# A change to a kernel

A Trainium2 kernel in raw Bass for eight cores. Each change is traced through the code before it is run; then its result is given, and at the end why.

## The inputs

From the reference program:

~~~python
kernel_name = 'mk_sandwich_d1_jaxref_2048_6850a5'
def setup_inputs(seed: int = 0):
    np.random.seed(seed)
    _w = jnp.asarray
    def _L0_attn_setup():
        import jax, jax.numpy as jnp
        import numpy as np
        HEADS = 16
        key = jax.random.key(seed)
        ks = jax.random.split(key, 5)
        B, T, D = (2, 2048, 2048)
        s = 0.02
        return {'x': jax.random.normal(ks[0], (B, T, D), dtype=jnp.float32), 'Wq': jax.random.normal(ks[1], (D, D), dtype=jnp.float32) * s, 'Wk': jax.random.normal(ks[2], (D, D), dtype=jnp.float32) * s, 'Wv': jax.random.normal(ks[3], (D, D), dtype=jnp.float32) * s, 'Wo': jax.random.normal(ks[4], (D, D), dtype=jnp.float32) * s}
    _L0_attn_in = _L0_attn_setup()
    def _L0_ffn_setup():
        import jax, jax.numpy as jnp
        import numpy as np
        D_MODEL = 2048
        D_EXPERT = 8192
        EPS = 1e-08
        def ternary_quant(w):
            scale = jnp.mean(jnp.abs(w)) + EPS
            q = jnp.clip(jnp.round(w / scale), -1.0, 1.0) * scale
            return w + jax.lax.stop_gradient(q - w)
        key = jax.random.key(seed)
        k_x, k_up, k_gate, k_down = jax.random.split(key, 4)
        std_in = 1.0 / np.sqrt(D_MODEL)
        std_exp = 1.0 / np.sqrt(D_EXPERT)
        return {'x': jax.random.normal(k_x, (4, 2048, D_MODEL), dtype=jnp.float32), 'W_up': jax.random.normal(k_up, (D_EXPERT, D_MODEL), dtype=jnp.float32) * std_in, 'W_gate': jax.random.normal(k_gate, (D_EXPERT, D_MODEL), dtype=jnp.float32) * std_in, 'W_down': jax.random.normal(k_down, (D_MODEL, D_EXPERT), dtype=jnp.float32) * std_exp}
    _L0_ffn_in = _L0_ffn_setup()
    _d = {
        "L0_attn_x": _L0_attn_in["x"],
        "L0_attn_Wq": _L0_attn_in["Wq"],
        "L0_attn_Wk": _L0_attn_in["Wk"],
        "L0_attn_Wv": _L0_attn_in["Wv"],
        "L0_attn_Wo": _L0_attn_in["Wo"],
        "L0_ffn_W_up": _L0_ffn_in["W_up"],
        "L0_ffn_W_gate": _L0_ffn_in["W_gate"],
        "L0_ffn_W_down": _L0_ffn_in["W_down"],
    }
    _x0 = _d["L0_attn_x"]
    _d["L0_attn_x"] = jax.random.normal(jax.random.fold_in(jax.random.key(seed), 1), (4, 2048, 2048), dtype=_x0.dtype)
    del _x0
    return _d
~~~

## The kernel

This version passes the check below. Parts that the changes do not touch are left out, as marked.

~~~python
import math
import numpy as np
import ml_dtypes
import concourse.bass as bass
import concourse.mybir as mybir
F32 = mybir.dt.float32
BF16 = mybir.dt.bfloat16
AF = mybir.ActivationFunctionType
ALU = mybir.AluOpType
AX = mybir.AxisListType
BF = ml_dtypes.bfloat16
class Par:
    def __init__(self, T=2048, D=2048, E=8192, B=4, NG=2, SUPER=8):
        self.T, self.D, self.E, self.B = T, D, E, B
        self.H = D // 128
        self.TT = T // 128
        self.QT = self.TT // 2
        self.TQ = T // 2
        self.DC = D // 128
        self.EC = E // 128
# ... lines 21 to 23 left out
        self.SUPER = min(SUPER, self.EC)
        assert self.EC % self.SUPER == 0
        self.NSUP = self.EC // self.SUPER
# ... lines 27 to 39 left out
def core_consts(par: Par, parity: int):
    TT, TQ = par.TT, par.TQ
# ... lines 42 to 50 left out
    for c in range(TT):
        if par.n_c[c] == 0:
            continue
        last = par.prefix(parity, c)[-1]
# ... lines 55 to 66 left out
    return dict(masks=masks.astype(BF), Gmat=G.astype(BF),
                counts=counts.astype(BF), Umat=U.astype(BF),
                ident=np.eye(128, dtype=np.float32))
def host_layouts(par, Wq, Wk, Wv, Wo, Wup, Wgate, Wdown):
    DC, EC, D = par.DC, par.EC, par.D
    def colmajor(Wm):
        a = Wm.reshape(DC, 128, DC, 128)
        return np.ascontiguousarray(a.transpose(2, 1, 0, 3)).reshape(DC, 128, D)
# ... lines 75 to 91 stand in the diff
    WkL = nc.dram_tensor("WkL", [DC, 128, D], F32, kind="ExternalInput").ap()
    WvR = nc.dram_tensor("WvR", [DC, 128, D], F32, kind="ExternalInput").ap()
    WoR = nc.dram_tensor("WoR", [DC, 128, D], F32, kind="ExternalInput").ap()
    UpL = nc.dram_tensor("UpL", [EC, 128, D], F32, kind="ExternalInput").ap()
    GateL = nc.dram_tensor("GateL", [EC, 128, D], F32, kind="ExternalInput").ap()
    DownR = nc.dram_tensor("DownR", [EC, 128, D], F32, kind="ExternalInput").ap()
    masks_in = nc.dram_tensor("masks", [TT, 128, 128], BF16, kind="ExternalInput").ap()
    G_in = nc.dram_tensor("Gmat", [TT, TQ], BF16, kind="ExternalInput").ap()
# ... lines 100 to 102 left out
    out_d = nc.dram_tensor("out", [TQ, D], F32, kind="ExternalOutput").ap()
    x1_spill = nc.dram_tensor("x1_spill", [TQ, D], F32, kind="Internal").ap()
    den_spill = nc.dram_tensor("den_spill", [H, TQ], F32, kind="Internal").ap()
    def at(handle, name, shape, dt, delta=0):
        addr = nc.lookup_mloc(handle).addr + delta
        return nc.alloc_sbuf_tensor_at(name, list(shape), dt, offset=addr).ap()
# ... lines 109 to 138 stand in the diff
    def sb(name, shape, dt=F32):
# ... lines 140 to 159 stand in the diff
    rstd = [sb(f"rstd{i}", (128, 1)) for i in range(3)]
    sc_misc = sb("sc_misc", (1, 8), F32)
    s_up = sb("s_up", (128, 8), F32)
    s_gate = sb("s_gate", (128, 8), F32)
    s_down = sb("s_down", (128, 8), F32)
    epsd = sb("epsd", (128, 1), F32)
    epsb = sb("epsb", (128, 1), F32)
    epsp = sb("epsp", (128, 1), F32)
    issq = sb("issq", (128, 1), F32)
    R01 = nc.alloc_psum_tensor("R01", [128, 2048], F32).ap()
    R23 = nc.alloc_psum_tensor("R23", [128, 2048], F32).ap()
    psS = [R01[:, 0:1024], R01[:, 1024:2048]]
    psOH, psDen = R23[:, 0:1024], R23[:, 1024:2048]
# ... lines 173 to 179 stand in the diff
    hq_Tv = hq_T.rearrange("p (c t) -> p c t", c=DC)
    h2_Tv = h2_T.rearrange("p (c t) -> p c t", c=DC)
    S = nc.alloc_semaphore
    c_in = S("c_in")
    c_v, c_a = S("c_v"), S("c_a")
    l1_x, l1_y = [S(f"l1_x{i}") for i in range(3)], [S(f"l1_y{i}") for i in range(3)]
    l1_st, l1_mv, l1_ln, l1_rs = S("l1_st"), S("l1_mv"), S("l1_ln"), S("l1_rs")
    l1_nm, l1_xn, l1_tr = S("l1_nm"), S("l1_xn"), S("l1_tr")
# ... lines 188 to 198 left out
    sv, sp = S("sv"), S("sp")
    wo_in = [S("wo_in0"), S("wo_in1")]
    wm, we = S("wm"), S("we")
    x2_x, x2_y = [S(f"x2_x{i}") for i in range(3)], [S(f"x2_y{i}") for i in range(3)]
    x2_s, x2_t = [S(f"x2_s{i}") for i in range(3)], [S(f"x2_t{i}") for i in range(3)]
    a_st, a_mv, a_ln, a_rs, a_nm, a_xn, a_x1 = [S("a_" + n) for n in ("st", "mv", "ln", "rs", "nm", "xn", "x1")]
    b_st, b_mv, b_ln, b_rs, b_nm, b_xn, b_tr = [S("b_" + n) for n in ("st", "mv", "ln", "rs", "nm", "xn", "tr")]
# ... lines 206 to 217 stand in the diff
        return 2 * nb + tb
    def pj_k(gi, hh, tb):
        return 2 * DC + 24 * gi + 4 * hh + tb
    def pj_v(gi, st):
# ... lines 222 to 227 stand in the diff
        ec, wi = divmod(i, 3)
        return wi, ec, absP[:, wi * 72 + ec:wi * 72 + ec + 1]
    def abs_q(nb):
        return [2 * nb, 2 * nb + 1]
    def abs_k(gi, hh):
# ... lines 233 to 236 left out
    with nc.Block() as blk:
        @blk.sync
        def _(sy):
            for i in range(NT1):
                if i >= 3:
                    sy.wait_ge(l1_tr, 4 * (i - 2))
                sy.dma_start(out=xt[i % 3][:, 0:hD], in_=x1_src(i)[:, 0:hD]).then_inc(l1_x[i % 3], 16)
            for i in range(NABS):
                wi, ec, _ = abs_of(i)
                if i < 2:
                    sy.wait_ge(l1_tr, 4 * (NT1 - 2 + i))
                else:
                    sy.wait_ge(ab_f[i % 2], i // 2)
                src = (UpL, GateL, DownR)[wi]
                sy.dma_start(out=xt[i % 2], in_=src[ec]).then_inc(ab_x[i % 2], 16)
            for h in range(H):
                sy.wait_ge(ds, 16 * (h + 1))
                if h >= 2:
                    sy.wait_ge(bc, h - 1)
                sy.dma_start(out=den_r[h % 2], in_=den_spill[h:h + 1, :]).then_inc(dr[h % 2], 16)
            def ld2(qk):
                if qk < 2:
                    sy.wait_ge(ab_f[qk], NABS // 2)
                elif qk == 2:
                    sy.wait_ge(wm, 4 * DC)
                else:
                    sy.wait_ge(b_tr, 4 * (qk - 2))
                sy.dma_start(out=xt[qk % 3][:, 0:hD],
                             in_=xq[qk * 128:(qk + 1) * 128, 0:hD]).then_inc(x2_x[qk % 3], 16)
            ld2(0)
            ld2(1)
            for qk in range(QT):
                if qk + 2 < QT:
                    ld2(qk + 2)
                sy.wait_ge(a_x1, qk + 1)
                sy.dma_start(out=x1_spill[qk * 128:(qk + 1) * 128, 0:hD],
                             in_=xt[qk % 3][:, 0:hD]).then_inc(x2_s[qk % 3], 16)
# ... lines 274 to 304 stand in the diff
                        in_=masks_in.rearrange("c p n -> p c n")).then_inc(c_in, 16)
            g.dma_start(out=G_b[:, :], in_=G_in[:, :]).then_inc(c_in, 16)
            g.dma_start(out=counts_b[:, :], in_=counts_in[:, :]).then_inc(c_in, 16)
            g.dma_start(out=U_b.rearrange("p (c n) -> p c n", c=TT),
                        in_=U_in.rearrange("c p n -> p c n")).then_inc(c_in, 16)
            g.dma_start(out=ident_b[:, :], in_=ident_in[:, :]).then_inc(c_in, 16)
            for i in range(NT1):
                if i >= 3:
                    g.wait_ge(l1_tr, 4 * (i - 2))
                g.dma_start(out=xt[i % 3][:, hD:D], in_=x1_src(i)[:, hD:D]).then_inc(l1_y[i % 3], 16)
            def ld_w(src, pair):
                g.dma_start(out=wpair[pair][0], in_=src[:, 0:hD]).then_inc(w_in[pair], 16)
                g.dma_start(out=wpair[pair][1], in_=src[:, hD:D]).then_inc(w_in[pair], 16)
# ... lines 318 to 342 left out
            for db in range(4):
                for dc in range(DC):
                    j = db * DC + dc
                    if j >= 2:
                        g.wait_ge(wm, j - 1)
                    g.dma_start(out=wos[j % 2][:, 0:512],
                                in_=WoR[dc][:, db * 512:(db + 1) * 512]).then_inc(wo_in[j % 2], 16)
            def ld2(qk):
                if qk < 2:
                    g.wait_ge(ab_f[qk], NABS // 2)
                elif qk == 2:
                    g.wait_ge(wm, 4 * DC)
                else:
                    g.wait_ge(b_tr, 4 * (qk - 2))
                g.dma_start(out=xt[qk % 3][:, hD:D],
                            in_=xq[qk * 128:(qk + 1) * 128, hD:D]).then_inc(x2_y[qk % 3], 16)
            ld2(0)
            ld2(1)
            for qk in range(QT):
                if qk + 2 < QT:
                    ld2(qk + 2)
# ... lines 364 to 405 stand in the diff
            v.memset(epsp[:, :], 1.0).then_inc(c_v, 1)
            for k, add in enumerate((D24, -1.0, -D24)):
                v.wait_ge(c_v, k + 1)
                v.tensor_single_scalar(epsp[:, :], epsp[:, :], add, ALU.add).then_inc(c_v, 1)
            for buf, val in ((ones128, 1.0), (onesrow, 1.0), (onescol, 1.0),
                             (epsb, 1e-5), (issq, float(T))):
                v.memset(buf[:, :], val).then_inc(c_v, 1)
            v.wait_ge(c_v, 8)
            v.tensor_single_scalar(epsb[:, :], epsb[:, :], 2.526212491824791e-13, ALU.add).then_inc(c_v, 1)
            def st1(i):
# ... lines 416 to 425 left out
                v.bn_aggr(mv[i % 3][:, :], stats[:, 0:24]).then_inc(l1_mv, 1)
# ... lines 427 to 491 left out
            def step(ins):
                nonlocal n_sv
                ins.then_inc(sv, 1)
                n_sv += 1
                v.wait_ge(sv, n_sv)
# ... lines 497 to 515 left out
            step(v.tensor_single_scalar(sc_misc[:, 0:3], sc_misc[:, 0:3], p.QEPS, ALU.add))
            v.wait_ge(sp, 2)
            for buf, col in ((s_up, 0), (s_gate, 1), (s_down, 2)):
                s_ps = psS[1][:, col:col + 1]
                for dst, mul in ((0, -1.0), (1, 0.5), (2, -0.5)):
                    step(v.tensor_single_scalar(buf[:, dst:dst + 1], s_ps, mul, ALU.mult))
                step(v.tensor_single_scalar(buf[:, 3:4], s_ps, epsp[:, 0:1], ALU.mult))
# ... lines 523 to 529 stand in the diff
                v.wait_ge(wm, DC * (db + 1))
                for qk in range(QT):
                    v.tensor_copy(attn_out[:, qk * D + db * 512:qk * D + (db + 1) * 512], bank[qk]).then_inc(we, 1)
            def ao(qk):
                return attn_out[:, qk * D:(qk + 1) * D]
            def st_a(qk):
# ... lines 536 to 539 left out
                v.wait_ge(we, 4 * QT)
                for c in range(4):
                    b = v.bn_stats(stats[:, c * 6:c * 6 + 6], ao(qk)[:, c * 512:(c + 1) * 512])
                b.then_inc(a_st, 1)
                v.wait_ge(a_st, qk + 1)
                if qk >= 3:
                    v.wait_ge(b_ln, qk - 2)
                v.bn_aggr(mv[qk % 3][:, :], stats[:, 0:24]).then_inc(a_mv, 1)
            st_a(0)
            for qk in range(QT):
                r = qk % 3
                v.wait_ge(a_rs, qk + 1)
                v.wait_ge(a_mv, qk + 1)
                if qk >= 3:
                    v.wait_ge(b_xn, qk - 2)
                v.tensor_scalar(nmr[r][:, :], mv[r][:, 0:1], -1.0, rstd[r][:, 0:1],
                                ALU.mult, ALU.mult).then_inc(a_nm, 1)
# ... lines 557 to 559 left out
                v.tensor_add(xt[r], xt[r], ao(qk)).then_inc(a_x1, 1)
# ... lines 561 to 563 left out
                v.wait_ge(a_mv, min(qk + 2, QT))
# ... lines 565 to 568 left out
                v.bn_aggr(mv[r][:, :], stats[:, 0:24]).then_inc(b_mv, 1)
                v.wait_ge(b_rs, qk + 1)
                v.wait_ge(b_mv, qk + 1)
                v.tensor_scalar(nmr[r][:, :], mv[r][:, 0:1], -1.0, rstd[r][:, 0:1],
                                ALU.mult, ALU.mult).then_inc(b_nm, 1)
                for grp in (0, 2):
                    v.wait_ge(b_tr, 4 * qk + grp + 1)
                    v.tensor_copy(h2_Tv[:, grp * 4:grp * 4 + 4, qk * 128:(qk + 1) * 128],
                                  psTr[0].rearrange("p (j t) -> p j t", j=4)).then_inc(b_ev[0], 1)
            def add_signs(ec):
                for s, dst in enumerate((tUp[ec % 2][:, 0:hD], tUp[ec % 2][:, hD:D],
# ... lines 580 to 643 stand in the diff
                v.wait_ge(f_rs, qk + 1)
                v.wait_ge(f_mv, qk + 1)
                if qk >= 3:
                    v.wait_ge(f_xn, qk - 2)
                v.tensor_scalar(nmr[r][:, :], mv[r][:, 0:1], -1.0, rstd[r][:, 0:1],
# ... lines 649 to 658 stand in the diff
            s.activation(issq[:, :], issq[:, :], AF.Ln).then_inc(c_a, 1)
            s.wait_ge(c_a, 1)
            s.activation(issq[:, :], issq[:, :], AF.Exp, scale=-0.5).then_inc(c_a, 1)
            def rs1(i):
                r = rstd[i % 3]
# ... lines 664 to 666 left out
                s.activation(r[:, :], mv[i % 3][:, 1:2], AF.Ln, bias=epsb[:, 0:1]).then_inc(l1_ln, 1)
                s.wait_ge(l1_ln, i + 1)
                s.activation(r[:, :], r[:, :], AF.Exp, scale=-0.5).then_inc(l1_rs, 1)
            s.wait_ge(c_v, 10)
            rs1(0)
            for i in range(NT1):
                s.wait_ge(l1_nm, i + 1)
                s.wait_ge(l1_rs, i + 1)
                s.activation(xt[i % 3], xt[i % 3], AF.Identity, bias=nmr[i % 3][:, 0:1],
                             scale=rstd[i % 3][:, 0:1]).then_inc(l1_xn, 1)
# ... lines 677 to 684 left out
            def absum(tiles):
                for i in tiles:
                    wi, ec, col = abs_of(i)
                    if wi == 2:
                        s.wait_ge(ab_x[i % 2], 16 * (i // 2 + 1))
                        s.activation(xt[i % 2], xt[i % 2], AF.Abs, accum_out=col).then_inc(ab_f[i % 2], 1)
            for nb in range(DC):
                absum(abs_q(nb))
            for gi in range(NGRP):
                for hh in range(NG):
                    absum(abs_k(gi, hh))
                for hh in range(NG):
                    h = gi * NG + hh
                    for c in range(TT):
# ... lines 699 to 703 left out
                        s.activation(strip[c % 2][:, 0:cols], psS[c % 2][:, 0:cols], AF.Exp).then_inc(sx, 1)
# ... lines 705 to 708 left out
                    s.activation(den_f[:, :], den_f[:, :], AF.Exp, scale=-1.0).then_inc(di, 1)
            def rs(n, of_mv, of_ln, of_rs, rot, bias):
                s.wait_ge(of_mv, n + 1)
                s.activation(rstd[rot][:, :], mv[rot][:, 1:2], AF.Ln, bias=bias).then_inc(of_ln, 1)
                s.wait_ge(of_ln, n + 1)
# ... lines 714 to 719 stand in the diff
                s.wait_ge(a_nm, qk + 1)
                s.wait_ge(a_rs, qk + 1)
                s.activation(ao(qk), ao(qk), AF.Identity, bias=nmr[r][:, 0:1],
                             scale=rstd[r][:, 0:1]).then_inc(a_xn, 1)
                if qk + 1 < QT:
# ... lines 725 to 731 left out
                s.wait_ge(x2_t[r], 16 * (qk // 3 + 1))
                s.activation(xt[r], xt[r], AF.Identity, bias=nmr[r][:, 0:1],
                             scale=rstd[r][:, 0:1]).then_inc(b_xn, 1)
                for grp in (1, 3):
# ... lines 736 to 774 stand in the diff
                        s.wait_ge(f_nm, qk - 1)
                    rs(qk + 1, f_mv, f_ln, f_rs, (qk + 1) % 3, epsd[:, 0:1])
        @blk.tensor
        def _(t):
            t.wait_ge(c_in, 80)
            for i in range(NT1):
                t.wait_ge(l1_xn, i + 1)
                for grp in range(4):
                    half = grp % 2
                    used = 2 * i + grp // 2
                    if used:
                        t.wait_ge(l1_ev[half], used)
                    for j in range(4):
                        dc = grp * 4 + j
                        ins = t.transpose(psTr[half][:, j * 128:(j + 1) * 128],
                                          xt[i % 3][:, dc * 128:(dc + 1) * 128], ident_b[:, :])
                    ins.then_inc(l1_tr, 1)
# ... lines 792 to 794 left out
            def proj(n, rhs, tb, pair):
                if n >= 8:
                    t.wait_ge(ev, n - 7)
                for dc in range(DC):
                    wsl = wpair[pair][dc // 8]
                    ins = t.matmul(bank[n % 8], wsl[:, (dc % 8) * 128:(dc % 8 + 1) * 128],
# ... lines 801 to 807 left out
            for gi in range(NGRP):
# ... lines 809 to 817 left out
                for st in range(TT):
                    n = pj_v(gi, st)
                    t.wait_ge(ev, n - 7)
                    for dc in range(DC):
                        ins = t.matmul(bank[n % 8][:, 0:gw], h_Tv[:, dc, st * 128:(st + 1) * 128],
# ... lines 823 to 826 left out
                for c in range(TT):
                    ins = t.matmul(psDen[0:TT, 0:gw], U_b[:, c * TT:(c + 1) * TT],
# ... lines 829 to 831 left out
                for hh in range(NG):
# ... lines 833 to 846 left out
                    for c in range(TT):
# ... lines 848 to 857 left out
                        for qb in range((cols + 511) // 512):
                            wdt = min(512, cols - qb * 512)
                            ins = t.matmul(psDen[:, qb * 512:qb * 512 + wdt], ones128[:, :],
# ... lines 861 to 864 left out
                        for qb in range((cols + 511) // 512):
                            wdt = min(512, cols - qb * 512)
                            ins = t.matmul(psOH[:, qb * 512:qb * 512 + wdt],
# ... lines 868 to 871 left out
                    for qb in range(2):
                        ins = t.matmul(psOH[:, qb * 512:(qb + 1) * 512],
# ... lines 874 to 879 left out
            for h in range(H):
# ... lines 881 to 883 left out
                for qb in range(2):
                    ins = t.matmul((psDen, psOH)[h % 2][:, qb * 512:(qb + 1) * 512], onesrow[0:1, :],
# ... lines 886 to 891 left out
            t.matmul(psS[0][0:1, 0:6], onescol[:, :], ap6, start=True, stop=True,
                     skip_group_check=True).then_inc(sp, 1)
            t.wait_ge(sv, 18)
            t.matmul(psS[1][:, 0:3], onesrow[0:1, :], sc_misc[0:1, 0:3], start=True, stop=True,
                     skip_group_check=True).then_inc(sp, 1)
            t.wait_ge(om, H)
            t.wait_ge(sv, 42)
            for db in range(4):
                for dc in range(DC):
                    j = db * DC + dc
                    t.wait_ge(wo_in[j % 2], 16 * (j // 2 + 1))
                    for qk in range(QT):
                        if dc == 0 and db > 0:
                            t.wait_ge(we, QT * (db - 1) + qk + 1)
                        ins = t.matmul(bank[qk], outheads[:, dc * TQ + qk * 128:dc * TQ + (qk + 1) * 128],
                                       wos[j % 2][:, 0:512], start=(dc == 0), stop=(dc == DC - 1),
                                       skip_group_check=True)
                    ins.then_inc(wm, 1)
            t.wait_ge(we, 4 * QT)
            for qk in range(QT):
                t.wait_ge(b_xn, qk + 1)
                for grp in range(4):
                    half = grp % 2
                    used = 2 * qk + grp // 2
                    if used:
                        t.wait_ge(b_ev[half], used)
                    for j in range(4):
                        dc = grp * 4 + j
                        ins = t.transpose(psTr[half][:, j * 128:(j + 1) * 128],
                                          xt[qk % 3][:, dc * 128:(dc + 1) * 128], ident_b[:, :])
# ... lines 922 to 955 stand in the diff
    WqL, WkL, WvR, WoR, UpL, GateL, DownR = lay
    consts = [core_consts(par, parity) for parity in (0, 1)]
    in_maps, perms = [], []
    for core in range(2 * par.B):
        b, parity = core // 2, core % 2
        own = par.owned[parity]
        perm = np.concatenate([np.arange(g * 128, (g + 1) * 128) for g in own])
        perms.append(perm)
        cc = consts[parity]
        in_maps.append(dict(
            xs=x[b], xq=np.ascontiguousarray(x[b][perm]),
            WqL=WqL, WkL=WkL, WvR=WvR, WoR=WoR,
            UpL=UpL, GateL=GateL, DownR=DownR,
# ... lines 969 to 990 left out
~~~

## The check

Each version is built for the chip and then run in the instruction-level simulator with its race detector on. The run must end, and the outputs must be finite and agree with the reference within bounds. A version can fail by a data race, a semaphore race, a deadlock, NaN or inf, wrong values, a read of memory that it has not written, or a refusal by the build. The simulator fills memory that was never written with NaN and refuses most reads of bytes that still belong to an earlier tile. The race detector takes semaphore waits and drains, with what follows from them, as order. Queue order serves between TensorE's matmuls and transposes, except in the row-tile case below; on another engine it does not order a compute instruction's write after an earlier compute instruction's read, whatever the distance. It also counts as data races, when nothing orders them, two engines on one PSUM bank and 32-partition quadrant, reads included; two matmuls from different row tiles of one tiling mode into one bank and quadrant; and two Pool instructions in which different Q7 cores both read or both write the same 16 partitions, the cores being counted from each operand's start partition. A wait on an engine's compute instruction covers its earlier compute instructions. Most reads of SBUF or PSUM bytes last written under another tensor's name are refused, padding included.

## Change 1, to the kernel above

~~~diff
--- before.py
+++ after.py
@@ -75,17 +75,22 @@
     def up_tiles(Wm):
         a = Wm.reshape(EC, 128, DC, 128)
         return np.ascontiguousarray(a.transpose(0, 3, 2, 1)).reshape(EC, 128, D)
+    def down_slabs(Wm):
+        a = np.ascontiguousarray(Wm.T).reshape(EC // 4, 4, 128, 4, D // 4)
+        return np.ascontiguousarray(a.transpose(3, 0, 2, 1, 4)).reshape(EC, 128, D)
     return (colmajor(Wq), colmajor(Wk),
             np.ascontiguousarray(Wv.reshape(DC, 128, D)),
             np.ascontiguousarray(Wo.reshape(DC, 128, D)),
             up_tiles(Wup), up_tiles(Wgate),
-            np.ascontiguousarray(np.ascontiguousarray(Wdown.T).reshape(EC, 128, D)))
+            down_slabs(Wdown))
 def build_program(p: Par):
     nc = bass.Bass("TRN2", target_bir_lowering=False)
     D, T, TQ, TT, QT, DC, EC = p.D, p.T, p.TQ, p.TT, p.QT, p.DC, p.EC
     H, NG, NGRP, SUPER, NSUP = p.H, p.NG, p.NGRP, p.SUPER, p.NSUP
     hD = D // 2
     gw = NG * 128
+    NGR = EC // 2
+    LASTG, LASTQ = 3, 8
     xs = nc.dram_tensor("xs", [T, D], F32, kind="ExternalInput").ap()
     xq = nc.dram_tensor("xq", [TQ, D], F32, kind="ExternalInput").ap()
     WqL = nc.dram_tensor("WqL", [DC, 128, D], F32, kind="ExternalInput").ap()
@@ -109,30 +114,28 @@
     arena_a_h = nc.alloc_sbuf_tensor("arena_a", [128, DC * T], BF16)
     h_T = arena_a_h.ap()
     attn_out = at(arena_a_h, "attn_out", (128, QT * D), F32)
-    down_acc = at(arena_a_h, "down_acc", (128, QT * D), F32)
-    arena_b = nc.alloc_sbuf_tensor("arena_b", [128, DC * TQ], BF16).ap()
-    hq_T = outheads = ternDown = arena_b
-    arena_c = nc.alloc_sbuf_tensor("arena_c", [128, H * TQ], BF16).ap()
-    Qb = h2_T = arena_c
+    x1f = [at(arena_a_h, f"x1f{i}", (128, D), F32, delta=4 * i * D) for i in range(QT)]
+    arena_bc_h = nc.alloc_sbuf_tensor("arena_bc", [128, DC * TQ + H * TQ], BF16)
+    arena_bc = arena_bc_h.ap()
+    hq_T = outheads = arena_bc[:, 0:DC * TQ]
+    Qb = h2_T = arena_bc[:, DC * TQ:DC * TQ + H * TQ]
+    fs_ = [at(arena_bc_h, f"fs{i}", (128, hD), F32, delta=4 * i * hD) for i in range(4)]
+    fsUp, fsGt = fs_[0:2], fs_[2:4]
+    tt_ = [at(arena_bc_h, f"tt{i}", (128, D), BF16, delta=16 * hD + 2 * i * D) for i in range(4)]
+    tUp, tGt = tt_[0:2], tt_[2:4]
+    down_out = at(arena_bc_h, "down_out", (128, QT * 3 * 512), F32, delta=16 * hD)
+    fsDn = [fsUp[0], fsGt[0], fsUp[1], fsGt[1]]
     o1, o2, o3 = NG * T, NG * T + TT * gw, NG * T + TT * gw + DC * gw
     d_attn = o3 + 2 * TQ + TT * 128
-    d_ffn = SUPER * TQ + 4 * D
-    arena_d_h = nc.alloc_sbuf_tensor("arena_d", [128, max(d_attn, d_ffn, 8192)], BF16)
+    arena_d_h = nc.alloc_sbuf_tensor("arena_d", [128, d_attn], BF16)
     arena_d = arena_d_h.ap()
     Kg, Vg, wvg = arena_d[:, 0:o1], arena_d[:, o1:o2], arena_d[:, o2:o3]
     bc_sb = at(arena_d_h, "bc_sb", (128, TQ), F32, delta=2 * o3)
     den_f = at(arena_d_h, "den_f", (1, TQ), F32, delta=2 * o3)
     masks_b = arena_d[:, o3 + 2 * TQ:o3 + 2 * TQ + TT * 128]
-    s0 = SUPER * TQ
-    hidden = arena_d[:, 0:s0]
-    tUp = [arena_d[:, s0 + i * D:s0 + (i + 1) * D] for i in (0, 1)]
-    tGt = [arena_d[:, s0 + i * D:s0 + (i + 1) * D] for i in (2, 3)]
     arena_x_h = nc.alloc_sbuf_tensor("arena_x", [128, 3 * D], F32)
     arena_x = arena_x_h.ap()
     xt = [arena_x[:, i * D:(i + 1) * D] for i in range(3)]
-    fsUp = [arena_x[:, i * hD:(i + 1) * hD] for i in (0, 1)]
-    fsGt = [arena_x[:, i * hD:(i + 1) * hD] for i in (2, 3)]
-    fsDn = [arena_x[:, i * hD:(i + 1) * hD] for i in (4, 5)]
     wqk = [at(arena_x_h, f"wqk{i}", (128, hD), BF16, delta=(8 + i) * D) for i in range(4)]
     wpair = [(wqk[0], wqk[1]), (wqk[2], wqk[3])]
     wos = [at(arena_x_h, f"wos{i}", (128, D), BF16, delta=(8 + 2 * i) * D) for i in (0, 1)]
@@ -140,20 +143,29 @@
         return nc.alloc_sbuf_tensor(name, list(shape), dt).ap()
     strip = [sb("stripA", (128, QT * 128), BF16), sb("stripB", (128, QT * 128), BF16)]
     silu_t = sb("silu_t", (128, TQ), BF16)
-    den_r = [sb("den_fA", (1, TQ)), sb("den_fB", (1, TQ))]
-    counts_b = sb("counts_b", (1, TQ), BF16)
+    den_h = nc.alloc_sbuf_tensor("den_fAB", [128, 2 * TQ], F32)
+    den_r = [den_h.ap()[0:1, 0:TQ], den_h.ap()[0:1, TQ:2 * TQ]]
+    counts_h = nc.alloc_sbuf_tensor("counts_b", [128, TQ], BF16)
+    counts_b = counts_h.ap()[0:1, :]
     G_b_h = nc.alloc_sbuf_tensor("G_b", [TT, TQ], BF16)
     G_b = G_b_h.ap()
     qmC = at(G_b_h, "qmC", (128, hD), BF16)
     qm_sign = [strip[0], qmC]
-    qm_down = strip[1]
+    hid = [at(arena_a_h, f"hidA{i}", (128, TQ), BF16, delta=2 * i * TQ) for i in range(32)] + \
+          [at(arena_d_h, f"hidD{i}", (128, TQ), BF16, delta=2 * i * TQ) for i in range(16)] + \
+          [at(arena_x_h, f"hidX{i}", (128, TQ), BF16, delta=2 * i * TQ) for i in range(12)] + \
+          [at(den_h, f"hidN{i}", (128, TQ), BF16, delta=2 * i * TQ) for i in range(4)]
+    tdn = [strip[1], counts_h.ap(), sb("tdn2", (128, TQ), BF16), silu_t]
+    tdl = [at(arena_d_h, f"tdl{i}", (128, TQ), BF16, delta=2 * i * TQ) for i in range(LASTQ)]
     U_b = sb("U_b", (128, TT * TT), BF16)
     ident_b = sb("ident_b", (128, 128), F32)
     ones128 = sb("ones128", (128, 128), BF16)
     onesrow = sb("onesrow", (1, 128), F32)
     onescol = sb("onescol", (128, 1), F32)
     vsufT = sb("vsufT", (TT, gw), BF16)
-    absP = sb("absP", (128, 3 * 72), F32)
+    absP_h = nc.alloc_sbuf_tensor("absP", [128, 3 * 72], F32)
+    absP = absP_h.ap()
+    fstats = at(absP_h, "fstats", (128, 24 * QT), F32)
     stats = sb("stats", (128, 24), F32)
     mv = [sb(f"mv{i}", (128, 2)) for i in range(3)]
     nmr = [sb(f"nmr{i}", (128, 1)) for i in range(3)]
@@ -173,7 +185,7 @@
     psTr = [R01[:, 0:512], R23[:, 0:512]]
     bank = [R01[:, i * 512:(i + 1) * 512] for i in range(4)] + \
            [R23[:, i * 512:(i + 1) * 512] for i in range(4)]
-    psDown = [R01, R23]
+    bankD = [bank[i] for i in (0, 1, 4, 5, 2, 3, 6, 7)]
     psUp = [psS[0], psS[1]]
     psGt = [psOH, psDen]
     h_Tv = h_T.rearrange("p (c t) -> p c t", c=DC)
@@ -206,12 +218,12 @@
     b_ev = [S("b_ev0"), S("b_ev1")]
     fu_x = [S("fu_x0"), S("fu_x1")]
     fg_x = [S("fg_x0"), S("fg_x1")]
-    fd_x = [S("fd_x0"), S("fd_x1")]
-    sg, ta, tl, tq, td = S("sg"), S("ta"), S("tl"), S("tq"), S("td")
-    uu, gg, si, hd, dm, ac = S("uu"), S("gg"), S("si"), S("hd"), S("dm"), S("ac")
-    f_x, f_y = [S(f"f_x{i}") for i in range(3)], [S(f"f_y{i}") for i in range(3)]
+    fd_x = [S(f"fd_x{i}") for i in range(4)]
+    sg, ta, dg, td = S("sg"), S("ta"), S("dg"), S("td")
+    uu, gg, si, hd, dmg, dmt, ac = S("uu"), S("gg"), S("si"), S("hd"), S("dmg"), S("dmt"), S("ac")
+    f_x = [S(f"f_x{i}") for i in range(QT)]
     f_st, f_mv, f_ln, f_rs, f_nm, f_xn, f_ad = [S("f_" + n) for n in ("st", "mv", "ln", "rs", "nm", "xn", "ad")]
-    f_s, f_t = [S(f"f_s{i}") for i in range(3)], [S(f"f_t{i}") for i in range(3)]
+    f_s, f_t = S("f_s"), S("f_t")
     NT1 = TT + QT
     NABS = 3 * EC
     def pj_q(nb, tb):
@@ -222,6 +234,21 @@
         return 2 * DC + 24 * gi + 8 + st
     def w_count(load):
         return 32 * (load // 2 + 1)
+    def last(db):
+        return LASTQ if db == 3 else LASTG
+    def down_at(n):
+        db, gr = divmod(n, NGR)
+        if db == 3 and gr >= NGR - LASTQ:
+            return db, gr, tdl[gr - (NGR - LASTQ)]
+        return db, gr, tdn[n % 4]
+    def down_read(n):
+        db, gr = divmod(n, NGR)
+        if gr < NGR - last(db):
+            return dmg, db * (NGR - LASTG) + gr + 1
+        return dmt, QT * (db + 1)
+    def down_src(n):
+        db, gr = divmod(n, NGR)
+        return DownR[db * (EC // 4) + gr // 2][:, (gr % 2) * hD:(gr % 2 + 1) * hD]
     def x1_src(i):
         return xs[i * 128:(i + 1) * 128, :] if i < TT else xq[(i - TT) * 128:(i - TT + 1) * 128, :]
     def abs_of(i):
@@ -274,31 +301,30 @@
             for ec in range(EC):
                 for half in (0, 1):
                     if ec == 0:
-                        sy.wait_ge(b_tr, 4 * 7)
+                        sy.wait_ge(wm, 4 * DC)
                     else:
                         sy.wait_ge(sg, 4 * (ec - 1) + half + 1)
                     sy.dma_start(out=fsUp[half], in_=UpL[ec][:, half * hD:(half + 1) * hD]).then_inc(fu_x[half], 16)
-            def ld3(qk):
-                if qk == 0:
-                    sy.wait_ge(sg, 4 * EC)
-                elif qk == 2:
-                    sy.wait_ge(tq, 2 * EC)
-                elif qk >= 3:
-                    sy.wait_ge(f_s[qk % 3], 16 * (qk // 3))
-                sy.dma_start(out=xt[qk % 3][:, 0:hD],
-                             in_=x1_spill[qk * 128:(qk + 1) * 128, 0:hD]).then_inc(f_x[qk % 3], 16)
             for i in range(3):
                 sy.wait_ge(x2_s[i], 16 * len(range(i, QT, 3)))
-            ld3(0)
-            ld3(1)
+                sy.wait_ge(x2_t[i], 16 * len(range(i, QT, 3)))
+            for n in range(0, 4 * NGR, 2):
+                if n < 4:
+                    sy.wait_ge(sg, 4 * (EC - 1) + n // 2 + 1)
+                else:
+                    sy.wait_ge(dg, n - 3)
+                sy.dma_start(out=fsDn[n % 4], in_=down_src(n)).then_inc(fd_x[n % 4], 16)
+                qk = (n - 3 * NGR - 4) // 2
+                if 0 <= qk < QT:
+                    sy.wait_ge(dmg, 3 * (NGR - LASTG) + 2 * qk + 2)
+                    sy.dma_start(out=x1f[qk][:, 0:hD],
+                                 in_=x1_spill[qk * 128:(qk + 1) * 128, 0:hD]).then_inc(f_x[qk], 16)
+                    sy.dma_start(out=x1f[qk][:, hD:D],
+                                 in_=x1_spill[qk * 128:(qk + 1) * 128, hD:D]).then_inc(f_x[qk], 16)
             for qk in range(QT):
-                if qk + 2 < QT:
-                    ld3(qk + 2)
                 sy.wait_ge(f_ad, qk + 1)
-                sy.dma_start(out=out_d[qk * 128:(qk + 1) * 128, 0:hD],
-                             in_=xt[qk % 3][:, 0:hD]).then_inc(f_s[qk % 3], 16)
-            for i in range(3):
-                sy.wait_ge(f_s[i], 16 * len(range(i, QT, 3)))
+                sy.dma_start(out=out_d[qk * 128:(qk + 1) * 128, 0:hD], in_=x1f[qk][:, 0:hD]).then_inc(f_s, 16)
+            sy.wait_ge(f_s, 16 * QT)
         @blk.gpsimd
         def _(g):
             g.dma_start(out=masks_b.rearrange("p (c n) -> p c n", c=TT),
@@ -364,42 +390,23 @@
                 g.wait_ge(a_x1, qk + 1)
                 g.dma_start(out=x1_spill[qk * 128:(qk + 1) * 128, hD:D],
                             in_=xt[qk % 3][:, hD:D]).then_inc(x2_t[qk % 3], 16)
-            def ld_gate(ec):
+            for ec in range(EC):
                 for half in (0, 1):
                     if ec == 0:
-                        g.wait_ge(b_tr, 4 * 8)
+                        g.wait_ge(wm, 4 * DC)
                     else:
                         g.wait_ge(sg, 4 * (ec - 1) + 2 + half + 1)
                     g.dma_start(out=fsGt[half], in_=GateL[ec][:, half * hD:(half + 1) * hD]).then_inc(fg_x[half], 16)
-            def ld_down(ec):
-                for half in (0, 1):
-                    if ec > 0:
-                        g.wait_ge(tq, 2 * (ec - 1) + half + 1)
-                    g.dma_start(out=fsDn[half], in_=DownR[ec][:, half * hD:(half + 1) * hD]).then_inc(fd_x[half], 16)
-            for ec in range(EC):
-                ld_gate(ec)
-                ld_down(ec)
-            def ld3(qk):
-                if qk == 0:
-                    g.wait_ge(sg, 4 * EC)
-                elif qk == 2:
-                    g.wait_ge(tq, 2 * EC)
-                elif qk >= 3:
-                    g.wait_ge(f_t[qk % 3], 16 * (qk // 3))
-                g.dma_start(out=xt[qk % 3][:, hD:D],
-                            in_=x1_spill[qk * 128:(qk + 1) * 128, hD:D]).then_inc(f_y[qk % 3], 16)
-            for i in range(3):
-                g.wait_ge(x2_t[i], 16 * len(range(i, QT, 3)))
-            ld3(0)
-            ld3(1)
+            for n in range(1, 4 * NGR, 2):
+                if n < 4:
+                    g.wait_ge(sg, 4 * (EC - 1) + 2 + n // 2 + 1)
+                else:
+                    g.wait_ge(dg, n - 3)
+                g.dma_start(out=fsDn[n % 4], in_=down_src(n)).then_inc(fd_x[n % 4], 16)
             for qk in range(QT):
-                if qk + 2 < QT:
-                    ld3(qk + 2)
                 g.wait_ge(f_ad, qk + 1)
-                g.dma_start(out=out_d[qk * 128:(qk + 1) * 128, hD:D],
-                            in_=xt[qk % 3][:, hD:D]).then_inc(f_t[qk % 3], 16)
-            for i in range(3):
-                g.wait_ge(f_t[i], 16 * len(range(i, QT, 3)))
+                g.dma_start(out=out_d[qk * 128:(qk + 1) * 128, hD:D], in_=x1f[qk][:, hD:D]).then_inc(f_t, 16)
+            g.wait_ge(f_t, 16 * QT)
         @blk.vector
         def _(v):
             D24 = float(1.5 * 2.0 ** -24)
@@ -523,7 +530,7 @@
                 step(v.tensor_single_scalar(buf[:, 4:5], buf[:, 3:4], -1.0, ALU.mult))
                 step(v.tensor_tensor(buf[:, 6:7], buf[:, 1:2], buf[:, 3:4], ALU.add))
                 step(v.tensor_single_scalar(buf[:, 5:6], buf[:, 6:7], -1.0, ALU.mult))
-            step(v.tensor_tensor(epsd[:, :], s_down[:, 0:1], s_down[:, 0:1], ALU.mult))
+            step(v.tensor_tensor(epsd[:, :], s_down[:, 1:2], s_down[:, 1:2], ALU.mult))
             step(v.reciprocal(epsd[:, :], epsd[:, :]))
             step(v.tensor_tensor(epsd[:, :], epsd[:, :], epsb[:, :], ALU.mult))
             for db in range(4):
@@ -580,64 +587,47 @@
                                          tGt[ec % 2][:, 0:hD], tGt[ec % 2][:, hD:D])):
                     v.wait_ge(sg, 4 * ec + s + 1)
                     v.tensor_add(dst, dst, qm_sign[s % 2][:, 0:hD]).then_inc(ta, 1)
-            def quant_down(ec):
-                sup, ecl = divmod(ec, SUPER)
-                for half in (0, 1):
-                    k = 2 * ec + half
-                    dst = ternDown[:, ecl * D + half * hD:ecl * D + (half + 1) * hD]
-                    qm = qm_down[:, 0:hD]
-                    v.wait_ge(fd_x[half], 16 * (ec + 1))
-                    if sup > 0:
-                        v.wait_ge(dm, 8 * sup)
-                    v.tensor_scalar(dst, fsDn[half], s_down[:, 1:2], s_down[:, 4:5],
-                                    ALU.add, ALU.is_lt).then_inc(tl, 1)
-                    if k > 0:
-                        v.wait_ge(td, k)
-                    v.tensor_scalar(qm, fsDn[half], s_down[:, 1:2], s_down[:, 3:4],
-                                    ALU.subtract, ALU.is_gt).then_inc(tq, 1)
-                    v.wait_ge(tl, k + 1)
-                    v.wait_ge(tq, k + 1)
-                    v.tensor_tensor(dst, qm, dst, ALU.subtract).then_inc(td, 1)
+            def add_down(n):
+                _, _, dst = down_at(n)
+                v.wait_ge(dg, n + 1)
+                v.tensor_add(dst, dst, qm_sign[n % 2][:, 0:hD]).then_inc(td, 1)
             add_signs(0)
-            quant_down(0)
-            for sup in range(NSUP):
-                for ecl in range(SUPER):
-                    ec = sup * SUPER + ecl
-                    if ec + 1 < EC and (ec + 1) % SUPER != 0:
-                        add_signs(ec + 1)
-                        quant_down(ec + 1)
-                    v.wait_ge(gg, 2 * (ec + 1))
-                    v.wait_ge(si, ec + 1)
-                    if sup > 0:
-                        v.wait_ge(dm, 8 * sup)
-                    v.scalar_tensor_tensor(hidden[:, ecl * TQ:(ecl + 1) * TQ], psGt[ec % 2],
-                                           s_gate[:, 1:2], silu_t[:, 0:TQ],
-                                           ALU.mult, ALU.mult).then_inc(hd, 1)
-                if sup + 1 < NSUP:
-                    add_signs((sup + 1) * SUPER)
-                for tki in range(QT):
-                    v.wait_ge(dm, 8 * sup + tki + 1)
-                    dst = down_acc[:, tki * D:(tki + 1) * D]
-                    if sup == 0:
-                        v.tensor_copy(dst, psDown[tki % 2]).then_inc(ac, 1)
-                    else:
-                        v.wait_ge(ac, 8 * (sup - 1) + tki + 1)
-                        v.tensor_add(dst, dst, psDown[tki % 2]).then_inc(ac, 1)
-                if sup + 1 < NSUP:
-                    quant_down((sup + 1) * SUPER)
-            def da(qk):
-                return down_acc[:, qk * D:(qk + 1) * D]
+            for ec in range(EC):
+                if ec + 1 < EC:
+                    add_signs(ec + 1)
+                else:
+                    for n in range(3):
+                        add_down(n)
+                v.wait_ge(gg, 2 * (ec + 1))
+                v.wait_ge(si, ec + 1)
+                v.scalar_tensor_tensor(hid[ec], psGt[ec % 2], s_gate[:, 1:2], silu_t[:, 0:TQ],
+                                       ALU.mult, ALU.mult).then_inc(hd, 1)
+            def dout(db, qk):
+                return down_out[:, (qk * 3 + db) * 512:(qk * 3 + db + 1) * 512]
+            def fst(db, qk):
+                return fstats[:, qk * 24 + db * 6:qk * 24 + db * 6 + 6]
+            for db in range(4):
+                for gr in range(NGR):
+                    n = db * NGR + gr
+                    if n >= 3 and not (db > 0 and gr == 0):
+                        add_down(n)
+                    if db > 0 and 2 <= gr < 2 + QT:
+                        qk = gr - 2
+                        if qk == 0:
+                            v.wait_ge(ac, QT * db)
+                        v.bn_stats(fst(db - 1, qk), dout(db - 1, qk)).then_inc(f_st, 1)
+                if db < 3:
+                    add_down((db + 1) * NGR)
+                    for qk in range(QT):
+                        v.wait_ge(dmt, QT * db + qk + 1)
+                        v.tensor_copy(dout(db, qk), bankD[qk]).then_inc(ac, 1)
             def st_f(qk):
-                v.wait_ge(ac, 8 * (NSUP - 1) + qk + 1)
-                if qk > 0:
-                    v.wait_ge(f_mv, qk)
-                for c in range(4):
-                    b = v.bn_stats(stats[:, c * 6:c * 6 + 6], da(qk)[:, c * 512:(c + 1) * 512])
-                b.then_inc(f_st, 1)
-                v.wait_ge(f_st, qk + 1)
+                v.wait_ge(dmt, QT * 3 + qk + 1)
+                v.bn_stats(fst(3, qk), bankD[qk]).then_inc(f_st, 1)
+                v.wait_ge(f_st, QT * 3 + qk + 1)
                 if qk >= 3:
                     v.wait_ge(f_ln, qk - 2)
-                v.bn_aggr(mv[qk % 3][:, :], stats[:, 0:24]).then_inc(f_mv, 1)
+                v.bn_aggr(mv[qk % 3][:, :], fstats[:, qk * 24:qk * 24 + 24]).then_inc(f_mv, 1)
             st_f(0)
             for qk in range(QT):
                 r = qk % 3
@@ -649,10 +639,10 @@
                                 ALU.mult, ALU.mult).then_inc(f_nm, 1)
                 if qk + 1 < QT:
                     st_f(qk + 1)
-                v.wait_ge(f_x[r], 16 * (qk // 3 + 1))
-                v.wait_ge(f_y[r], 16 * (qk // 3 + 1))
+                v.wait_ge(f_x[qk], 32)
                 v.wait_ge(f_xn, qk + 1)
-                v.tensor_add(xt[r], xt[r], da(qk)).then_inc(f_ad, 1)
+                v.tensor_add(x1f[qk][:, 0:1536], x1f[qk][:, 0:1536], down_out[:, qk * 1536:(qk + 1) * 1536])
+                v.tensor_add(x1f[qk][:, 1536:D], x1f[qk][:, 1536:D], bankD[qk]).then_inc(f_ad, 1)
         @blk.scalar
         def _(s):
             s.wait_ge(c_v, 9)
@@ -714,6 +704,18 @@
                 s.activation(rstd[rot][:, :], rstd[rot][:, :], AF.Exp, scale=-0.5).then_inc(of_rs, 1)
             def ao(qk):
                 return attn_out[:, qk * D:(qk + 1) * D]
+            def signs(ec):
+                for k, (fs, x_in, sc, tern) in enumerate((
+                        (fsUp[0], fu_x[0], s_up, tUp[ec % 2][:, 0:hD]), (fsUp[1], fu_x[1], s_up, tUp[ec % 2][:, hD:D]),
+                        (fsGt[0], fg_x[0], s_gate, tGt[ec % 2][:, 0:hD]), (fsGt[1], fg_x[1], s_gate, tGt[ec % 2][:, hD:D]))):
+                    n = 4 * ec + k
+                    s.wait_ge(x_in, 16 * (ec + 1))
+                    if ec >= 2:
+                        s.wait_ge(gg, 2 * (ec - 1))
+                    s.activation(tern, fs, AF.Sign, bias=sc[:, 5:6])
+                    if n >= 2:
+                        s.wait_ge(ta, n - 1)
+                    s.activation(qm_sign[k % 2][:, 0:hD], fs, AF.Sign, bias=sc[:, 6:7]).then_inc(sg, 1)
             rs(0, a_mv, a_ln, a_rs, 0, epsb[:, 0:1])
             for qk in range(QT):
                 r = qk % 3
@@ -736,39 +738,43 @@
                     s.wait_ge(b_tr, 4 * qk + grp + 1)
                     s.activation(h2_Tv[:, grp * 4:grp * 4 + 4, qk * 128:(qk + 1) * 128],
                                  psTr[1].rearrange("p (j t) -> p j t", j=4), AF.Identity).then_inc(b_ev[1], 1)
-            def signs(ec):
-                for k, (fs, x_in, sc, tern) in enumerate((
-                        (fsUp[0], fu_x[0], s_up, tUp[ec % 2][:, 0:hD]), (fsUp[1], fu_x[1], s_up, tUp[ec % 2][:, hD:D]),
-                        (fsGt[0], fg_x[0], s_gate, tGt[ec % 2][:, 0:hD]), (fsGt[1], fg_x[1], s_gate, tGt[ec % 2][:, hD:D]))):
-                    n = 4 * ec + k
-                    s.wait_ge(x_in, 16 * (ec + 1))
-                    if ec >= 2:
-                        s.wait_ge(gg, 2 * (ec - 1))
-                    s.activation(tern, fs, AF.Sign, bias=sc[:, 5:6])
-                    if n >= 2:
-                        s.wait_ge(ta, n - 1)
-                    s.activation(qm_sign[k % 2][:, 0:hD], fs, AF.Sign, bias=sc[:, 6:7]).then_inc(sg, 1)
-            s.wait_ge(sv, 42)
-            signs(0)
-            for sup in range(NSUP):
-                for ecl in range(SUPER):
-                    ec = sup * SUPER + ecl
-                    if ec + 1 < EC and (ec + 1) % SUPER != 0:
-                        signs(ec + 1)
-                    s.wait_ge(uu, 2 * (ec + 1))
-                    if ec > 0:
-                        s.wait_ge(hd, ec)
-                    s.activation(silu_t[:, 0:TQ], psUp[ec % 2], AF.Silu, scale=s_up[:, 1:2]).then_inc(si, 1)
-                if sup + 1 < NSUP:
-                    signs((sup + 1) * SUPER)
-            def da(qk):
-                return down_acc[:, qk * D:(qk + 1) * D]
+                if qk == QT - 3:
+                    signs(0)
+            def signs_down(n):
+                _, _, dst = down_at(n)
+                s.wait_ge(fd_x[n % 4], 16 * (n // 4 + 1))
+                if n == 3:
+                    s.wait_ge(hd, EC)
+                elif 4 <= n < 4 * NGR - LASTQ:
+                    s.wait_ge(*down_read(n - 4))
+                if n == 4 * NGR - LASTQ:
+                    s.wait_ge(dmg, 3 * (NGR - LASTG) + NGR - LASTQ)
+                s.activation(dst, fsDn[n % 4], AF.Sign, bias=s_down[:, 5:6])
+                if n >= 2:
+                    s.wait_ge(td, n - 1)
+                else:
+                    s.wait_ge(ta, 4 * EC - 1 + n)
+                s.activation(qm_sign[n % 2][:, 0:hD], fsDn[n % 4], AF.Sign, bias=s_down[:, 6:7]).then_inc(dg, 1)
+            for ec in range(EC):
+                if ec + 1 < EC:
+                    signs(ec + 1)
+                else:
+                    for n in range(3):
+                        signs_down(n)
+                s.wait_ge(uu, 2 * (ec + 1))
+                if ec > 0:
+                    s.wait_ge(hd, ec)
+                s.activation(silu_t[:, 0:TQ], psUp[ec % 2], AF.Silu, scale=s_up[:, 1:2]).then_inc(si, 1)
+            for n in range(3, 4 * NGR):
+                signs_down(n)
             rs(0, f_mv, f_ln, f_rs, 0, epsd[:, 0:1])
             for qk in range(QT):
                 r = qk % 3
                 s.wait_ge(f_nm, qk + 1)
                 s.wait_ge(f_rs, qk + 1)
-                s.activation(da(qk), da(qk), AF.Identity, bias=nmr[r][:, 0:1],
+                da = down_out[:, qk * 1536:(qk + 1) * 1536]
+                s.activation(da, da, AF.Identity, bias=nmr[r][:, 0:1], scale=rstd[r][:, 0:1])
+                s.activation(bankD[qk], bankD[qk], AF.Identity, bias=nmr[r][:, 0:1],
                              scale=rstd[r][:, 0:1]).then_inc(f_xn, 1)
                 if qk + 1 < QT:
                     if qk + 1 >= 3:
@@ -922,34 +928,42 @@
                     ins.then_inc(b_tr, 1)
             t.wait_ge(b_ev[0], 2 * QT)
             t.wait_ge(b_ev[1], 2 * QT)
-            for sup in range(NSUP):
-                for ecl in range(SUPER):
-                    ec = sup * SUPER + ecl
-                    t.wait_ge(ta, 4 * (ec + 1))
-                    if ecl == 0 and sup > 0:
-                        t.wait_ge(ac, 8 * sup)
-                    if ecl >= 2:
-                        t.wait_ge(si, ec - 1)
-                        t.wait_ge(hd, ec - 1)
-                    for th in range(2):
-                        for w_t, reg, done in ((tUp[ec % 2], psUp[ec % 2], uu), (tGt[ec % 2], psGt[ec % 2], gg)):
-                            for dc in range(DC):
-                                ins = t.matmul(reg[:, th * 512:(th + 1) * 512], w_t[:, dc * 128:(dc + 1) * 128],
-                                               h2_Tv[:, dc, th * 512:(th + 1) * 512],
-                                               start=(dc == 0), stop=(dc == DC - 1), skip_group_check=True)
-                            ins.then_inc(done, 1)
-                t.wait_ge(hd, SUPER * (sup + 1))
-                t.wait_ge(td, 2 * SUPER * (sup + 1))
-                for tki in range(QT):
-                    if tki >= 2:
-                        t.wait_ge(ac, 8 * sup + tki - 1)
-                    for ecl in range(SUPER):
-                        for db in range(4):
-                            ins = t.matmul(psDown[tki % 2][:, db * 512:(db + 1) * 512],
-                                           hidden[:, ecl * TQ + tki * 128:ecl * TQ + (tki + 1) * 128],
-                                           ternDown[:, ecl * D + db * 512:ecl * D + (db + 1) * 512],
-                                           start=(ecl == 0), stop=(ecl == SUPER - 1), skip_group_check=True)
-                    ins.then_inc(dm, 1)
+            for ec in range(EC):
+                t.wait_ge(ta, 4 * (ec + 1))
+                if ec >= 2:
+                    t.wait_ge(si, ec - 1)
+                    t.wait_ge(hd, ec - 1)
+                for th in range(2):
+                    for w_t, reg, done in ((tUp[ec % 2], psUp[ec % 2], uu), (tGt[ec % 2], psGt[ec % 2], gg)):
+                        for dc in range(DC):
+                            ins = t.matmul(reg[:, th * 512:(th + 1) * 512], w_t[:, dc * 128:(dc + 1) * 128],
+                                           h2_Tv[:, dc, th * 512:(th + 1) * 512],
+                                           start=(dc == 0), stop=(dc == DC - 1), skip_group_check=True)
+                        ins.then_inc(done, 1)
+            def down(n, qk, e):
+                db, gr, tern = down_at(n)
+                return t.matmul(bankD[qk], hid[2 * gr + e][:, qk * 128:(qk + 1) * 128],
+                                tern[:, e * 512:(e + 1) * 512], start=(gr == 0 and e == 0),
+                                stop=(gr == NGR - 1 and e == 1), skip_group_check=True)
+            t.wait_ge(hd, EC - 1)
+            for db in range(4):
+                end = NGR - last(db)
+                for gr in range(end):
+                    t.wait_ge(td, db * NGR + gr + 1)
+                    for qk in range(QT):
+                        if gr == 0 and db > 0:
+                            t.wait_ge(ac, QT * (db - 1) + qk + 1)
+                        elif gr == 0 and qk == 4:
+                            t.wait_ge(hd, EC)
+                        for e in range(2):
+                            ins = down(db * NGR + gr, qk, e)
+                    ins.then_inc(dmg, 1)
+                t.wait_ge(td, (db + 1) * NGR)
+                for qk in range(QT):
+                    for gr in range(end, NGR):
+                        for e in range(2):
+                            ins = down(db * NGR + gr, qk, e)
+                    ins.then_inc(dmt, 1)
     return nc
 def make_in_maps(par, x, Wq, Wk, Wv, Wo, Wup, Wgate, Wdown):
     lay = host_layouts(par, Wq, Wk, Wv, Wo, Wup, Wgate, Wdown)
~~~

### Trace

1. The diff, hunk by hunk. Sizes used: D=T=2048, TQ=hD=1024, TT=16, QT=8, DC=16, EC=64, gw=256, NGR=32, LASTG=3, LASTQ=8.
 - Host: W_down is repacked into `down_slabs`; `DownR` keeps its shape [64,128,2048].
 - Arenas: b and c merge into `arena_bc`. `fs_`, `tt_` and `down_out` alias it, `x1f` and `hidA` alias arena_a, `hidD` and `tdl` alias arena_d, `hidX` aliases arena_x.
 - Small buffers: `den_fAB` and `counts_b` grow to 128 partitions; `hidN`, `tdn` and `fstats` alias or join small buffers.
 - PSUM: `bankD` reorders the eight banks.
 - Semaphores: four `fd_x`, eight `f_x`, new `dg`, `dmg`, `dmt`; `tl`, `tq`, `dm` go.
 - Helpers: `down_at`, `down_read`, `down_src`.
 - Sync: `fsUp` waits on `wm`; even down loads, x1 reloads and stores are rewritten.
 - Pool: `fsGt` waits on `wm`; odd down loads.
 - Vector: `epsd` uses column 1; `add_down` replaces `quant_down`; copies, statistics and final adds are rewritten.
 - ScalarE: `signs` moves up, `signs(0)` moves into the attention-output loop at `qk == QT - 3`; `signs_down` is new.
 - TensorE: the up/gate loop is flattened; the down projection runs as four db passes.

2. Bytes. `arena_bc` is 32768 bf16, 65536 B. `fs_` takes 0..16384, `tt_` 16384..32768, and `down_out` is 8*3*512*4 = 49152 B from 16384, ending at 65536. `hidA` is 32*2048 = 65536 B, `hidD` 16*2048 = 32768 B, equal to d_attn = 16384 bf16. `hidX` is 12*2048 = 24576 B, exactly 3*D*4. `hidN` is 8192 B, exactly den_fAB. `fstats` needs 192 of 216 columns. Every alias fits.

3. Does `fsUp` overwrite live `outheads`? The DMA waits `wm` at 4*DC = 64, and `wm` rises once per (db, dc) on the last matmul of each, 64 in all. TensorE finishes its matmuls in program order by the Trainium skill's TensorE page, so the last increment covers all reads of `outheads`. Closed.

4. Is the weight arithmetic kept? `Sign(w - col6) + Sign(w + col6)` gives twice the ternary value, as already used for up and gate. The down scale is thus 0.5*s, column 1, and `epsd` = epsb/(0.5 s)^2. The host slab index db*16 + gr//2, half gr%2, holds chunk pair 2gr, 2gr+1 with 512 columns each; the matmul pairs `hid[2*gr + e]` with `tern[:, e*512:...]`. Values agree.

5. ScalarE's new placement. After its b-phase of iteration qk, the loop runs
 `if qk == QT - 3: signs(0)`, so at the end of iteration 5. Its first instruction waits `s.wait_ge(x_in, 16 * (ec + 1))`, which is `fu_x[0]` >= 16. The scale columns are ready: the vector engine passed sv = 42 before producing the `a_nm` that ScalarE has already waited on, so dropping `s.wait_ge(sv, 42)` is harmless.

6. Who raises `fu_x[0]`? Only the sync line `sy.dma_start(out=fsUp[half], ...).then_inc(fu_x[half], 16)`. Its own wait, `wm` >= 64, is met long before. Where does it stand in sync's stream, though? Directly before it is
 `for qk in range(QT): ... sy.wait_ge(a_x1, qk + 1)` with the spill store, all eight trips. The old line 274, where the hunk opens, is the first line after that loop. Sync must therefore see `a_x1` >= 8 before it can issue the first `fsUp` load.

7. Can `a_x1` reach 8 while ScalarE stands at the end of iteration 5? `a_x1` rises in the vector loop at `v.tensor_add(xt[r], xt[r], ao(qk)).then_inc(a_x1, 1)`, once per trip, so eight needs vector trip 7.
 - Vector trip 6 contains `v.wait_ge(b_tr, 4 * qk + grp + 1)`, for grp 0 that is b_tr >= 25.
 - TensorE has raised `b_tr` 4*6 = 24 times after qk 0..5; the 25th comes in its trip 6, after `t.wait_ge(b_xn, qk + 1)` = 7.
 - `b_xn` 7 comes from the ScalarE activation on `xt[r]` in ScalarE trip 6, which stands after `signs(0)`.
 So the vector engine cannot leave trip 6, and `a_x1` stays at 7 or below. None of these lines is among the left-out ones.

8. Is there a way round? ScalarE's queue is strict FIFO by the Trainium skill, and a wait there holds all that follows. `fu_x[0]` starts at 0 and has no other incrementer. The cycle is: ScalarE waits fu_x[0]; sync waits a_x1 = 8; the vector engine waits b_tr = 25; TensorE waits b_xn = 7; ScalarE would give that in trip 6. Pool stands in the same way: its `fsGt` loads follow `g.wait_ge(a_x1, qk + 1)` for all eight stores. The hang follows on every schedule. In the old text `signs(0)` came after the whole loop, where b_xn = 8 was already given.

9. The remaining places, briefly. Down loads 0..3 wait sg 253, 255, 254, 256, each after the last sign read of that buffer. Later loads wait `dg` n-3, the sign of n-4. `tdl` over hidD0..7 is written after dmg = 87 + 24 = 111, when hid[32..47] have been read in db 3. `x1f[qk]` covers hidA 4qk..4qk+3, which groups 2qk and 2qk+1 read, and waits dmg 87 + 2qk + 2. At n=100 that asks for groups 96 and 97, already loaded, so no cycle there.

10. Is `hidX` written over a live spill source? ScalarE waits `x2_t` before rewriting `xt`, and sync's half is presumably awaited in a left-out line; the up matmuls follow all transposes, and `hid[48]` follows those matmuls. Nothing here would be met before step 8's stop.

11. `dout` copies over `tt_` and `h2_T` wait `dmt`, after all up and gate matmuls. `fst` reads of `dout` wait `ac` = 8*db. `bn_stats` and ScalarE on `bankD[qk]` work on 512 fp32 in one bank, and ScalarE follows `f_nm`, which follows the vector read. No earlier failure appears.

12. Weighing: spaces, values and the printed hand-overs of the down projection hold up. The early `signs(0)` closes a wait cycle through sync, the vector engine and TensorE in iterations 5 to 7, independent of timing. The forecast is a deadlock in the attention-output phase, before any up or gate matmul starts.

Verdict before the run: it deadlocks (chance of passing: 2 in 100).

### Result

The version deadlocked.

~~~text
DeadlockException: Deadlock detected!
simulate(): machine quiescent with 5 timeline(s) still parked — deadlock:
  Core 0: ACT waits for SP, SP waits for DVE, DVE waits for ACT.
  Core 0: ACT is stuck at I-6634 (EventSemaphore, just before kernel.py:715): fu_x0 (Sem178) is 0 and must be >= 16. SP I-654 (DMACopy, kernel.py:307) would add 16, but comes 5 instructions after I-649, where SP is stuck; 63 more instructions would add to it.
  Core 0: SP is stuck at I-649 (EventSemaphore, just before kernel.py:299): a_x1 (Sem168) is 6 and must be >= 7. DVE I-4074 (TensorTensor, kernel.py:567) would add 1, but comes 1 instruction after I-4073, where DVE is stuck; 1 more instruction would add to it.
  Core 0: DVE is stuck at I-4073 (EventSemaphore, just before kernel.py:567): a_xn (Sem167) is 6 and must be >= 7. ACT I-6650 (Activation, kernel.py:724) would add 1, but comes 16 instructions after I-6634, where ACT is stuck; 1 more instruction would add to it.
  Core 0: PE is stuck at I-15872 (EventSemaphore, just before kernel.py:926): b_xn (Sem174) is 6 and must be >= 7. ACT I-6664 (Activation, kernel.py:735) would add 1, but comes 30 instructions after I-6634, where ACT is stuck; 1 more instruction would add to it.
  Core 0: PL is stuck at I-1552 (EventSemaphore, just before kernel.py:391): a_x1 (Sem168) is 6 and must be >= 7. DVE I-4074 (TensorTensor, kernel.py:567) would add 1, but comes 1 instruction after I-4073, where DVE is stuck; 1 more instruction would add to it.
~~~

## Trying a fix

Steps 5 to 8 found the start of this cycle: ACT waits for fu_x0 in `signs(0)`, SP for a_x1 (by the run >= 7, not 8). DVE stops earlier than stated, at a_xn = 7. Early loads would not suffice: k = 2 waits for `ta`, raised only after DVE's loop. So `signs(0)` must follow the loop.

~~~diff
--- before.py
+++ after.py
@@ -739,6 +739,5 @@
                     s.activation(h2_Tv[:, grp * 4:grp * 4 + 4, qk * 128:(qk + 1) * 128],
                                  psTr[1].rearrange("p (j t) -> p j t", j=4), AF.Identity).then_inc(b_ev[1], 1)
-                if qk == QT - 3:
-                    signs(0)
+            signs(0)
             def signs_down(n):
                 _, _, dst = down_at(n)
~~~

With `signs(0)` after the eight trips, ACT gives a_xn, b_xn and b_ev in full, so SP and Pool reach their loads and DVE reaches `add_signs(0)`. No space or count changes. The risk is a fault the hang hid: the recounted waits of the down projection, `tdl`, `x1f`, `down_out` and the bank hand-overs hold, but the aliases over left-out attention lines stay unproved. A pass is the likelier result. Chance of passing: 85 in 100.

The patched version passed the check.

The run confirms that `signs(0)` after the eight trips ends the hang and that the aliases and down waits it hid pass this check; no chip was used. The patch cures the cycle and gives up the early placement, hence its overlap with the last trips. "So `signs(0)` must follow the loop" is too strong: moving the first `fsUp` and `fsGt` loads and `add_signs(0)` into their engines' loops, ahead of the waits that need ACT's trip 6, is an alternative.

## Why change 1 failed

The code decides this: each engine's stream is in order, so no wait may stand ahead of instructions that its own producers need. The early waits of `signs(0)` on `fg_x`, for Pool's `fsGt` loads, break that rule as its wait on `fu_x` does. In the kernel before the change, `signs(0)` followed the whole loop, and every trip could end first. A chip would hang too: the Trainium skill calls the ScalarE and VectorE queues strict FIFO, and unsatisfiable semaphore waits hang (chip not run).

The trace in hindsight. The forecast of a deadlock was right; steps 5 to 7 decided it.

Step 8, "sync waits a_x1 = 8; the vector engine waits b_tr = 25", is false: sync stops at a_x1 >= 7 with 6 counted, and DVE at a_xn >= 7, before its tensor_add of trip 6. That wait is on a left-out line. Step 12, "a wait cycle through sync, the vector engine and TensorE in iterations 5 to 7", is false: the cycle is ACT, SP and DVE, in trips 5 and 6; TensorE only hangs on it.

Step 7's bound on a_x1 holds; the value is 6. The trace missed the second cycle through `ta`. Step 10 rests on a left-out line. The down-projection checks were not reached in the failing run; the patched version keeps those lines and passed.

To carry over. When a block is hoisted into an earlier trip of one engine's loop, take every semaphore it waits on (here fu_x, fg_x and ta) and check that each producer stands, in its own engine's stream, before any wait that needs the hoisting engine's later trips.
